# A change to a kernel

A Trainium2 kernel in raw Bass. Each change is traced through the code before it is run; then its result is given, and at the end why.

## The inputs

From the reference program:

~~~python
kernel_name = 'mk_macaron_d1_jaxref_r8_4f13b4'
~~~

The reference program's inputs, by name, type and shape:

~~~text
L0_attn_x: float32 [4, 1024, 128]
L0_attn_Wq: float32 [128, 128]
L0_attn_Wk: float32 [128, 128]
L0_attn_Wv: float32 [128, 128]
L0_attn_Wo: float32 [128, 128]
L0_attn_gamma: float32 [128]
L0_attn_beta: float32 [128]
L0_attn_Wg1: float32 [128, 8]
L0_attn_Wg2: float32 [8, 128]
L0_ffn_Wr: float32 [8, 128]
L0_ffn_br: float32 [8]
L0_ffn_W1: float32 [8, 512, 128]
L0_ffn_b1: float32 [8, 512]
L0_ffn_W2: float32 [8, 128, 512]
L0_ffn_b2: float32 [8, 128]
~~~

## The kernel

This version passes the check below. Parts that the changes do not touch are left out, as marked.

~~~python
from collections import namedtuple
from contextlib import ExitStack
import numpy as np
import concourse.bass as bass
from concourse import mybir
F32 = mybir.dt.float32
BF16 = mybir.dt.bfloat16
I32 = mybir.dt.int32
ALU = mybir.AluOpType
ACT = mybir.ActivationFunctionType
AX_X = mybir.AxisListType.X
P = 128
BATCH, SEQ, D = 4, 1024, 128
STEPS = SEQ // P
TOKEN_TILES = BATCH * STEPS
EXPERTS, FF = 8, 512
FB = FF // P
GROUPS = 2
GROUP_STEPS = STEPS // GROUPS
GROUP_TILES = TOKEN_TILES // GROUPS
SLOT_TILES = GROUP_TILES + EXPERTS - 1
LAYER_TILES = GROUPS * SLOT_TILES
# ... lines 23 to 25 left out
HEADS = 16
HD = D // HEADS
PAIRS = HEADS // 2
UH = HD * HD
UW = HEADS * UH
# ... lines 31 to 44 left out
SLOT_BUFS = 4
ROLL = 2 * SLOT_BUFS
BIAS_W = FF + D
def step(k, it=0):
    return Step(2 * it + k, it + k // 2, k % 2)
def slot(k, it=0):
    return Slot(ROLL * it + k, ROLL // SLOT_BUFS * it + k // SLOT_BUFS, k % SLOT_BUFS, k % 2)
def wait(eng, sem, value):
    if isinstance(value, int) and value <= 0:
        return
    eng.wait_ge(sem, value)
def rolled(eng, body, first, loop_from, loop_to, end, by=2, edge=lambda: None):
# ... lines 57 to 67 stand in the diff
    def __init__(self, eng, owner, most):
        self.eng, self.owner, self.most, self.regs = eng, owner, most, {}
    def forget(self):
# ... lines 71 to 77 left out
        self.eng, self.sem, self.k = eng, sem, 0
# ... lines 79 to 82 left out
def build(nc, x, w1t, bias, w2t, wrt, br, wqkv, wg1t, wg2, wo, gamma, beta, decay, const, out):
    with ExitStack() as ctx:
# ... lines 85 to 88 left out
        def sem(name):
            return ctx.enter_context(nc.semaphore(name))
# ... lines 91 to 93 left out
        res = sb("res", [P, TOKEN_TILES * D])
        normed = sb("normed", [P, TOKEN_TILES * D])
        w1_sb = sb("w1_sb", [P, EXPERTS * FF])
        w2_sb = sb("w2_sb", [P, EXPERTS * FF])
        biases = sb("biases", [P, EXPERTS * BIAS_W])
# ... lines 99 to 107 left out
        gb_sb = sb("gb_sb", [P, 2])
        upper_bf = sb("upper_bf", [P, P], BF16)
        ones_bf = sb("ones_bf", [P, P], BF16)
        xn = [sb(f"xn{i}", [P, BATCH * D]) for i in range(2)]
        xnT = [sb(f"xnT{i}", [P, BATCH * P]) for i in range(2)]
        rn = [sb(f"rn{i}", [P, BATCH * D]) for i in range(2)]
        rnT = [sb(f"rnT{i}", [P, BATCH * P]) for i in range(2)]
        qkv = [sb(f"qkv{i}", [P, BATCH * 3 * D]) for i in range(2)]
        gateT = [sb(f"gateT{i}", [P, BATCH * P]) for i in range(2)]
        outer_all = sb("outer_all", [P, 2 * BATCH * UW])
        outer = [outer_all[:, i * BATCH * UW:(i + 1) * BATCH * UW] for i in range(2)]
        zeros = outer_all[:, 0:SLOT_TILES * D]
        slot_y = outer_all[:, 0:LAYER_TILES * D]
# ... lines 121 to 124 left out
        o_all = sb("o_all", [P, BATCH * D])
        o_n = sb("o_n", [P, BATCH * D])
        o_nT = sb("o_nT", [P, BATCH * P])
        o_gT = sb("o_gT", [P, BATCH * P])
        carry = sb("carry", [P, BATCH * D])
# ... lines 130 to 137 stand in the diff
        total = sb("total", [P, GROUP_TILES * EXPERTS])
        upto = sb("upto", [P, GROUP_TILES * EXPERTS])
        place = sb("place", [P, GROUP_TILES * EXPERTS])
        pick = place
# ... lines 142 to 153 left out
        AHEAD, OUTPUT, ROUTED = 0, BATCH, 2 * BATCH
# ... lines 155 to 159 left out
        bank = [pb(f"bank{i}") for i in range(8)]
# ... lines 161 to 163 left out
        ident = cst("ident")
        per_batch = lambda ap, w=D: ap.rearrange("p (b d) -> p b d", b=BATCH)
        of_step = lambda t, s, w=BATCH * D: t[:, bass.ds(s.n * w, w)]
# ... lines 167 to 174 left out
        rn_done, rnT_ready, rnT_copied, rows_kept = sem("rn_done"), sem("rnT_ready"), sem("rnT_copied"), sem("rows_kept")
        logits_ready, logits_added = sem("logits_ready"), sem("logits_added")
        logits_added0 = [sem(f"logits_added0_{g}") for g in range(GROUPS)]
        ln_chain0 = [sem(f"ln_chain0_{g}") for g in range(GROUPS)]
        route_chain, onehot_ready, counts_ready, counts_read, slots_known, owners_known = (
            by_unit("route_chain"), by_unit("onehot_ready"), by_unit("counts_ready"), by_unit("counts_read"),
            by_unit("slots_known"), by_unit("owners_known"))
        rows_sorted, tokens_sorted, tokens_loaded = by_unit("rows_sorted"), by_unit("tokens_sorted"), by_unit("tokens_loaded")
        fetched = [sem(f"fetched{c}") for c in range(STEPS)]
        slot_loaded = [[sem(f"slot_loaded{l}_{b}") for b in range(SLOT_BUFS)] for l in range(LAYERS)]
        slotT_ready, slotT_copied, up_done, b1_added, hT_ready, hT_copied, down_done, b2_added = (
            by_layer("slotT_ready"), by_layer("slotT_copied"), by_layer("up_done"), by_layer("b1_added"),
            by_layer("hT_ready"), by_layer("hT_copied"), by_layer("down_done"), by_layer("b2_added"))
        y_stored = [sem(f"y_stored{g}") for g in range(GROUPS)]
        res_stored, y_scattered = sem("res_stored"), sem("y_scattered")
        ln_chain, ln_ready, xn_done, xnT_ready, xnT_copied = (
            sem("ln_chain"), sem("ln_ready"), sem("xn_done"), sem("xnT_ready"), sem("xnT_copied"))
        qkv_ready, qkv_done, gate_ready, gate_done = sem("qkv_ready"), sem("qkv_done"), sem("gate_ready"), sem("gate_done")
        outer_done, kd_done, qT_ready, qdT_done = sem("outer_done"), sem("kd_done"), sem("qT_ready"), sem("qdT_done")
        state_ready, qS_done, o_in_done = sem("state_ready"), sem("qS_done"), sem("o_in_done")
        inter_ready, o_done, delta_ready, delta_masked, carry_done = (
            sem("inter_ready"), sem("o_done"), sem("delta_ready"), sem("delta_masked"), sem("carry_done"))
        on_done, onT_ready, onT_copied, gated, wo_ready, res_done = (
# ... lines 198 to 210 stand in the diff
            x_v = x.rearrange("(b c p) d -> p c b d", b=BATCH, p=P)
            out_v = out.rearrange("(b c p) d -> p c b d", b=BATCH, p=P)
            res_v = res[:, :].rearrange("p (c b d) -> p c b d", c=STEPS, b=BATCH)
            for c in range(STEPS):
                sp.dma_start(res_v[:, c], x_v[:, c]).then_inc(x_loaded[c], 16)
            sp.wait_ge(zeroed, 1)
# ... lines 217 to 220 left out
            for g in range(GROUPS):
                sp.dma_start(slot_tokens[g].rearrange("(p t) o -> p (t o)", p=P),
                             token_of[:, 0:SLOT_TILES]).then_inc(tokens_cleared, 16)
            AHEAD_LOADS = 5
            def experts(l):
                def load(s, g):
                    wait(sp, slotT_ready[l], s.n - SLOT_BUFS + 1)
                    sp.dma_start(slot_x[s.buf], slots_in[g][bass.ds((s.n - g * SLOT_TILES) * P, P), :]).then_inc(slot_loaded[l][s.buf], 16)
                def store(t, g):
# ... lines 230 to 259 stand in the diff
        @block.gpsimd
        def _(pool):
            pool.memset(zeros, 0.0).then_inc(zeroed, 1)
            pool.memset(token_of[:, :], NO_TOKEN).then_inc(no_token, 1)
            pool.memset(carry[:, :], 0.0).then_inc(carry_done, 1)
            def sort_rows(u):
                pool.wait_ge(rows_kept, u * GROUP_STEPS + GROUP_STEPS)
# ... lines 267 to 269 left out
                for t in range(GROUP_TILES):
                    at = (u % GROUPS * GROUP_TILES + t) * D
# ... lines 272 to 274 left out
            def sort_tokens(u):
                pool.wait_ge(token_ready, 1)
                pool.wait_ge(tokens_cleared, 16 * GROUPS)
                for t in range(GROUP_TILES):
                    at = u % GROUPS * GROUP_TILES + t
                    pool.indirect_dma_start(
                        slot_tokens[u % GROUPS], bass.IndirectOffsetOnAxis(ap=slot_of[u][:, t:t + 1], axis=0),
                        token[:, at:at + 1], None).then_inc(tokens_sorted[u], 16)
            def fetch(g, first, end):
                pool.wait_ge(y_stored[g], 16 * SLOT_TILES)
                for t in range(first, end):
                    at = (g * GROUP_TILES + t) * D
                    pool.indirect_dma_start(
# ... lines 288 to 297 stand in the diff
                        None, bounds_check=BATCH * SEQ - 1, oob_is_err=False,
                        compute_op=ALU.add).then_inc(y_scattered, 16)
            def decay_keys(n):
                pool.wait_ge(qkv_done, BATCH * (n + 1))
                wait(pool, delta_ready, n - 1)
# ... lines 303 to 305 left out
            def update_carry(n):
                pool.wait_ge(carry_done, n + 1)
                pool.tensor_tensor(carry_aged[:, :], carry[:, :], cst("decay_c").to_broadcast([P, BATCH * D]),
                                   ALU.mult).then_inc(carry_aged_done, 1)
                pool.wait_ge(carry_aged_done, n + 1)
                pool.wait_ge(delta_masked, n + 1)
                pool.tensor_tensor(carry[:, :], carry_aged[:, :], carry_new[:, :], ALU.add).then_inc(carry_done, 1)
            def outer_products(n):
                par = n % 2
# ... lines 315 to 330 stand in the diff
            share = GROUP_TILES // 4
            for n in range(STEPS):
                if n == 0:
                    pool.wait_ge(y_stored[1], 16 * SLOT_TILES)
# ... lines 335 to 338 left out
                    update_carry(n - 1)
                if n + 1 < STEPS:
# ... lines 341 to 350 stand in the diff
            act.dma_start(wr_sb[:, :], wrt).then_inc(router_loaded, 16)
            act.dma_start(br_sb[:, :], br.partition_broadcast(P)).then_inc(router_loaded, 16)
            act.wait_ge(x_loaded[GROUP_STEPS - 1], 16)
            act.dma_start(w1_sb[:, :], w1t).then_inc(expert_w_loaded, 16)
            act.dma_start(biases[:, :], bias.partition_broadcast(P)).then_inc(expert_w_loaded, 16)
# ... lines 356 to 361 left out
            def normalise(dst, src, par, col, done):
                for b in range(BATCH):
                    nc.scalar.activation(dst[:, b * D:(b + 1) * D], src(b), ACT.Identity,
                                         bias=shift[par][:, col + b:col + b + 1],
                                         scale=rstd[par][:, col + b:col + b + 1]).then_inc(done, 1)
            res_tile = lambda s: lambda b: res[:, bass.ds(s.n * BATCH * D + b * D, D)]
            def route_copy(r, par, src):
                act.wait_ge(rnT_ready, r + 1)
                wait(act, logits_ready, r - 1)
                nc.scalar.activation(rnT[par][:, :], src[:, :], ACT.Copy).then_inc(rnT_copied, 1)
            def expert_pass(l):
# ... lines 373 to 395 stand in the diff
                    act.wait_ge(qkv_ready, BATCH * s.n + b + 1)
                    nc.scalar.activation(qkv[s.par][:, b * 3 * D:(b + 1) * 3 * D], bank[3 + b % 2][:, 0:3 * D],
                                         ACT.Silu).then_inc(qkv_done, 1)
            def gate_tanh(s):
# ... lines 400 to 432 stand in the diff
                    at = slice((r * BATCH + b) * D, (r * BATCH + b + 1) * D)
                    last = nc.scalar.activation(normed[:, at], res[:, at], ACT.Identity, bias=shift[1][:, t:t + 1],
                                                scale=rstd[1][:, t:t + 1])
                last.then_inc(rows_kept, 1)
            for r in range(GROUP_STEPS):
                route_copy(r, r % 2, bank[r % 2])
            act.wait_ge(ln_chain0[1], SMALL + 2)
# ... lines 440 to 453 left out
        def _(dve):
            def tile_stats(col, src, tiles=BATCH):
                for b in range(tiles):
                    last = nc.vector.bn_stats(st[:, col + b, :], src(b))
                return last
# ... lines 459 to 505 left out
            def add_router_bias(at, src, tiles, added):
                n = tiles * EXPERTS
                nc.vector.tensor_tensor(
                    logits[:, bass.ds(at, n)].rearrange("p (b e) -> p b e", e=EXPERTS),
                    src[:, 0:n].rearrange("p (b e) -> p b e", e=EXPERTS),
                    br_sb[:, :].unsqueeze(1).to_broadcast([P, tiles, EXPERTS]), ALU.add).then_inc(added, 1)
# ... lines 512 to 516 left out
            def route_choose(u):
                chain, g, n = chains[u], u % GROUPS, n_counts
                if u < GROUPS:
                    dve.wait_ge(logits_added0[g], 1)
                else:
                    dve.wait_ge(logits_added, (g + 1) * GROUP_STEPS)
                spread = lambda t: t[:, :].unsqueeze(2).to_broadcast([P, GROUP_TILES, EXPERTS])
                lg, pk = by_tile(logits[:, g * n:(g + 1) * n]), by_tile(pick[:, :])
                chain.link(nc.vector.tensor_reduce(best[:, :], lg, AX_X, ALU.max))
                chain.link(nc.vector.tensor_tensor(pk, lg, spread(best), ALU.is_equal))
                chain.link(nc.vector.tensor_tensor(pk, pk, cst("prefer").unsqueeze(1).to_broadcast(
                    [P, GROUP_TILES, EXPERTS]), ALU.mult))
                chain.link(nc.vector.tensor_reduce(best[:, :], pk, AX_X, ALU.max))
                chain.link(nc.vector.tensor_tensor(as_tile(onehot), pk, spread(best), ALU.is_equal))
# ... lines 531 to 538 stand in the diff
                chain.link(nc.vector.tensor_tensor_scan(upto[:, :], cst("not_first"), total[:, :], 0.0, ALU.mult, ALU.add))
                chain.link(nc.vector.tensor_scalar(tiles_e[:, :], by_expert(upto)[:, :, GROUP_TILES - 1], P / 2 - 0.5,
                                                   1.0 / P, ALU.add, ALU.mult))
                chain.link(nc.vector.tensor_scalar(tiles_e[:, :], tiles_e[:, :], ROUND, -ROUND, ALU.add, ALU.add))
                chain.link(nc.vector.tensor_tensor_scan(ends_e[:, :], cst("ones")[:, 0:EXPERTS], tiles_e[:, :], 0.0,
                                                        ALU.mult, ALU.add))
            def route_place(u):
                chain = chains[u]
                nc.vector.tensor_tensor(base_e[:, :], ends_e[:, :], tiles_e[:, :], ALU.subtract)
                chain.link(nc.vector.tensor_tensor(place[:, :], place[:, :], upto[:, :], ALU.add))
                chain.link(nc.vector.tensor_tensor(place[:, :], place[:, :], total[:, :], ALU.subtract))
                chain.link(nc.vector.scalar_tensor_tensor(out=by_expert(place), in0=base_e[:, :].unsqueeze(2).to_broadcast(
                    [P, EXPERTS, GROUP_TILES]), scalar=float(P), in1=by_expert(place), op0=ALU.mult, op1=ALU.add))
                chain.link(nc.vector.tensor_tensor(place[:, :], place[:, :], onehot[:, :], ALU.mult))
                chain.link(nc.vector.tensor_reduce(slot_of_f[:, :], as_tile(place), AX_X, ALU.add))
                nc.vector.tensor_copy(slot_of[u][:, :], slot_of_f[:, :]).then_inc(slots_known[u], 1)
            def route_owners(u):
# ... lines 556 to 564 left out
                nc.vector.tensor_scalar(owner[u // GROUPS][:, g * SLOT_TILES:(g + 1) * SLOT_TILES], owner_f[:, :], float(FF), None,
                                        ALU.mult).then_inc(owners_known[u], 1)
            def route(u):
                for part in (route_choose, route_read_counts, route_count, route_place, route_owners):
                    part(u)
            def expert_pass(l):
                experts = Experts(dve, owner_bias[l], (EXPERTS - 1) * BIAS_W)
# ... lines 572 to 599 stand in the diff
            def front(s):
                dve.wait_ge(qT_ready, s.n + 1)
                wait(dve, inter_ready, s.n - 1)
                nc.vector.tensor_tensor(per_batch(qdT[s.par][:, :]), per_batch(bank[5][:, :]),
                                        cst("decay_q").unsqueeze(1).to_broadcast([P, BATCH, P]),
                                        ALU.mult).then_inc(qdT_done, 1)
# ... lines 606 to 634 left out
            def gate(s):
                dve.wait_ge(onT_copied, s.n + 1)
                dve.wait_ge(gate_done, s.n + 1)
                wait(dve, wo_ready, s.n)
                nc.vector.scalar_tensor_tensor(out=o_gT[:, :], in0=gateT[s.par][:, :], scalar=1.0, in1=o_nT[:, :],
                                               op0=ALU.add, op1=ALU.mult).then_inc(gated, 1)
            def residual(s):
# ... lines 642 to 693 stand in the diff
            dve.wait_ge(router_loaded, 32)
            nc.vector.tensor_copy(token[:, :], cst("token")).then_inc(token_ready, 1)
# ... lines 696 to 698 left out
            for g in range(GROUPS):
                dve.wait_ge(logits_ready, (g + 1) * GROUP_STEPS)
# ... lines 701 to 703 left out
            b2_ = biases[:, :].rearrange("p (e w) -> p e w", e=EXPERTS)[:, :, FF:BIAS_W]
            nc.vector.tensor_scalar(b2_, b2_, 0.5, None, ALU.mult).then_inc(b2_halved, 1)
            dve.wait_ge(b2_halved, 1)
            dve.wait_ge(slots_cleared, 16 * GROUPS)
# ... lines 708 to 713 stand in the diff
        @block.tensor
        def _(pe):
            mm = nc.tensor.matmul
            def transpose4(dst, src, done):
                for b in range(BATCH):
                    last = nc.tensor.transpose(dst[:, b * P:(b + 1) * P], src(b), ident)
                last.then_inc(done, 1)
            def route_product(r, par, dst, at):
                pe.wait_ge(rnT_copied, r + 1)
                for b in range(BATCH):
                    last = mm(dst[:, at + b * EXPERTS:at + (b + 1) * EXPERTS], rnT[par][:, b * P:(b + 1) * P], wr_sb[:, :],
                              start=True, stop=True)
                last.then_inc(logits_ready, 1)
# ... lines 727 to 757 stand in the diff
                    if 0 <= k < LAYER_TILES:
# ... lines 759 to 782 stand in the diff
                pe.wait_ge(xnT_copied, s.n + 1)
                wait(pe, qkv_done, BATCH * s.n + b - 1)
                if b == 0:
                    wait(pe, onT_copied, s.n - 2)
                if b == 1:
                    wait(pe, logits_added, s.n - 4)
                mm(bank[3 + b % 2][:, 0:3 * D], xnT[s.par][:, b * P:(b + 1) * P], wqkv_sb[:, :],
                   start=True, stop=True).then_inc(qkv_ready, 1)
            def gate_product(s):
# ... lines 792 to 798 stand in the diff
                    u = outer[s.par][:, :].rearrange("p (b w) -> p b w", b=BATCH)[:, :, (2 * h + a) * UH:(2 * h + a + 1) * UH]
                    to = bank[h % 3][:, :].rearrange("p (b a w) -> p b a w", b=BATCH, a=2)[:, :, a, :]
                    last = mm(to, decay_sb[:, (2 * h + a) * P:(2 * h + a + 1) * P], u, start=True, stop=True)
                last.then_inc(state_ready, 1)
            def inter_product(s):
# ... lines 804 to 806 left out
                for b in range(BATCH):
                    last = mm(bank[7][:, b * D:(b + 1) * D], qdT[s.par][:, b * P:(b + 1) * P], carry[:, b * D:(b + 1) * D],
# ... lines 809 to 820 left out
            def out_transpose(s):
                pe.wait_ge(on_done, BATCH * (s.n + 1))
                wait(pe, onT_copied, s.n)
                transpose4(bank[3], lambda b: o_n[:, b * D:(b + 1) * D], onT_ready)
            def out_product(s):
                pe.wait_ge(gated, s.n + 1)
                pe.wait_ge(o_done, min(s.n + 2, STEPS))
                for b in range(BATCH):
                    last = mm(bank[7][:, b * D:(b + 1) * D], o_gT[:, b * P:(b + 1) * P], wo_sb[:, :], start=True, stop=True)
                last.then_inc(wo_ready, 1)
            def route_transpose(s):
                pe.wait_ge(rn_done, BATCH * (s.n + 1))
                wait(pe, logits_added, s.n)
                transpose4(bank[4], lambda b: rn[s.par][:, b * D:(b + 1) * D], rnT_ready)
# ... lines 835 to 864 left out
            for g in range(GROUPS):
                for k in range(GROUP_STEPS + 1):
                    r = g * GROUP_STEPS + k
                    if k < GROUP_STEPS:
                        pe.wait_ge(rows_kept, r + 1)
                        wait(pe, rnT_copied, r - 1)
                        transpose4(bank[r % 2], lambda b: normed[:, (r * BATCH + b) * D:(r * BATCH + b + 1) * D], rnT_ready)
                    if k >= 1:
                        route_product(r - 1, (r - 1) % 2, bank[4 + g], (k - 1) * BATCH * EXPERTS)
                if g == 0:
                    pe.wait_ge(bf_ready, 1)
# ... lines 876 to 889 stand in the diff
                    route_counts(2)
                    pe.wait_ge(counts_read[2], 1)
            expert_pass(1)
def head_slopes():
    start = 2.0 ** (-2.0 ** (-(np.log2(HEADS) - 3)))
# ... lines 895 to 946 left out
~~~

## The check

Each version is built for the chip and then run in the instruction-level simulator with its race detector on. The run must end, and the outputs must be finite and agree with the reference within bounds. A version can fail by a data race, a semaphore race, a deadlock, NaN or inf, wrong values, a read of memory that it has not written, or a refusal by the build. The simulator fills memory that was never written with NaN and refuses most reads of bytes that still belong to an earlier tile. The race detector takes semaphore waits and drains, with what follows from them, as order. Queue order serves between TensorE's matmuls and transposes, except in the row-tile case below; on another engine it does not order a compute instruction's write after an earlier compute instruction's read, whatever the distance. It also counts as data races, when nothing orders them, two engines on one PSUM bank and 32-partition quadrant, reads included; two matmuls from different row tiles of one tiling mode into one bank and quadrant; and two Pool instructions in which different Q7 cores both read or both write the same 16 partitions, the cores being counted from each operand's start partition. A wait on an engine's compute instruction covers its earlier compute instructions. Most reads of SBUF or PSUM bytes last written under another tensor's name are refused, padding included.

## Change 1, to the kernel above

~~~diff
--- before.py
+++ after.py
@@ -57,11 +57,12 @@
     rounds = (loop_to - loop_from) // by
     for k in range(first, loop_from):
         body(k)
-    with eng.Fori(0, rounds) as it:
+    if rounds:
+        with eng.Fori(0, rounds) as it:
+            edge()
+            for k in range(loop_from, loop_from + by):
+                body(k, it)
         edge()
-        for k in range(loop_from, loop_from + by):
-            body(k, it)
-    edge()
     for k in range(loop_from + rounds * by, end):
         body(k)
 class Experts:
@@ -130,8 +131,8 @@
         carry_new = sb("carry_new", [P, BATCH * D])
         carry_aged = sb("carry_aged", [P, BATCH * D])
         h_pre, h_T = kd, qdT
-        slot_x = [o_all[:, i * D:(i + 1) * D] for i in range(SLOT_BUFS)]
-        slotT = [o_n[:, i * D:(i + 1) * D] for i in range(2)]
+        slot_x = [carry_aged[:, i * D:(i + 1) * D] for i in range(SLOT_BUFS)]
+        slotT = [carry_new[:, i * D:(i + 1) * D] for i in range(2)]
         logits = sb("logits", [P, TOKEN_TILES * EXPERTS])
         onehot = sb("onehot", [P, GROUP_TILES * EXPERTS])
         onehot_bf = sb("onehot_bf", [P, GROUP_TILES * EXPERTS], BF16)
@@ -198,13 +199,28 @@
             sem("on_done"), sem("onT_ready"), sem("onT_copied"), sem("gated"),
             sem("wo_ready"), sem("res_done"))
         b2_halved, carry_aged_done = sem("b2_halved"), sem("carry_aged_done")
-        counts = lambda u: bank[6] if u == 2 else bank[7]
-        COUNTS_AT = 2
-        TURNS = range(-2, STEPS + 3)
+        first_outer_done = sem("first_outer_done")
+        TURNS = range(-1, STEPS)
+        ln_turn = lambda k: max(k + 1, 0)
+        LAST_RES_AT = 4
+        EARLY_SCATTERS = 8
         ROUTE_TURN = GROUP_STEPS - 1 + 3
-        FIRST_ROLL, SECOND_ROLL = 2 * SLOT_BUFS, SLOT_TILES - 3
-        PASS_EDGES = (FIRST_ROLL, FIRST_ROLL + ROLL, SECOND_ROLL, SECOND_ROLL + ROLL, LAYER_TILES - (LAYER_TILES - 1 - SECOND_ROLL) % ROLL - 1)
+        slotT_bank, up_bank, hT_bank, down_bank = bank[0], bank[1], bank[2], bank[5]
+        counts_bank = bank[6]
+        SECOND_ROLL = SLOT_TILES - 3
+        FIRST_ROLL = [2 * SLOT_BUFS, SECOND_ROLL]
+        ROLL_END = SECOND_ROLL + (LAYER_TILES - 1 - SECOND_ROLL) // ROLL * ROLL
+        pass_edges = lambda l: ([FIRST_ROLL[l] + ROLL] if l == 0 else []) + [FIRST_ROLL[l], SECOND_ROLL, SECOND_ROLL + ROLL, ROLL_END]
         SMALL = 11
+        def outer_product(eng, n, half, b):
+            w = HEADS // 2
+            at = b * 3 * D + half * w * HD
+            k_ = qkv[n % 2][:, at + D:at + D + w * HD].unsqueeze(2).to_broadcast([P, w * HD, HD])
+            v_ = (qkv[n % 2][:, at + 2 * D:at + 2 * D + w * HD].rearrange("p (h e) -> p h e", e=HD)
+                  .unsqueeze(2).to_broadcast([P, w, HD, HD]))
+            u_ = outer[n % 2][:, b * UW + half * w * UH:b * UW + (half + 1) * w * UH]
+            return eng.tensor_tensor(u_.rearrange("p (h d e) -> p h d e", d=HD, e=HD),
+                                     k_.rearrange("p (h d) e -> p h d e", d=HD), v_, ALU.mult)
         block = ctx.enter_context(nc.Block())
         @block.sync
         def _(sp):
@@ -230,30 +246,35 @@
                     sp.wait_ge(b2_added[l], t + 1)
                     sp.dma_start(slots_out[g][bass.ds((t - g * SLOT_TILES) * P, P), :],
                                  slot_y[:, bass.ds(t * D, D)]).then_inc(y_stored[g], 16)
-                def move(k, it=0):
-                    if k + AHEAD_LOADS < LAYER_TILES:
-                        load(slot(k + AHEAD_LOADS, it), int(k + AHEAD_LOADS >= SLOT_TILES))
-                    if l == 0:
-                        if k >= 0:
-                            store(slot(k, it).n, int(k >= SLOT_TILES))
                 def load_tokens(g):
                     u = GROUPS * l + g
                     sp.wait_ge(tokens_sorted[u], 16 * GROUP_TILES)
                     sp.dma_start(token_of[:, g * SLOT_TILES:(g + 1) * SLOT_TILES],
                                  slot_tokens[g].rearrange("(t p) o -> p (t o)", p=P),
                                  allow_slow_non_contiguous=True).then_inc(tokens_loaded[u], 16)
+                def move(k, it=0):
+                    if l == 1 and k == LAST_RES_AT:
+                        store_res(STEPS - 1)
+                        load_tokens(0)
+                    if k + AHEAD_LOADS < LAYER_TILES:
+                        load(slot(k + AHEAD_LOADS, it), int(k + AHEAD_LOADS >= SLOT_TILES))
+                    if l == 0:
+                        if k >= 0:
+                            store(slot(k, it).n, int(k >= SLOT_TILES))
                 sp.wait_ge(rows_sorted[GROUPS * l], 16 * GROUP_TILES)
-                rolled(sp, move, -AHEAD_LOADS, SLOT_BUFS, SLOT_TILES - AHEAD_LOADS, SLOT_TILES - AHEAD_LOADS, by=ROLL)
+                rolled(sp, move, -AHEAD_LOADS, SLOT_BUFS if l == 0 else SLOT_TILES - AHEAD_LOADS, SLOT_TILES - AHEAD_LOADS,
+                       SLOT_TILES - AHEAD_LOADS, by=ROLL)
                 sp.wait_ge(rows_sorted[GROUPS * l + 1], 16 * GROUP_TILES)
+                rolled(sp, move, SLOT_TILES - AHEAD_LOADS, SLOT_TILES, LAYER_TILES - AHEAD_LOADS, LAYER_TILES, by=ROLL)
                 if l == 1:
-                    for g in range(GROUPS):
-                        load_tokens(g)
-                rolled(sp, move, SLOT_TILES - AHEAD_LOADS, SLOT_TILES, LAYER_TILES - AHEAD_LOADS, LAYER_TILES, by=ROLL)
+                    load_tokens(1)
             experts(0)
-            for c in range(STEPS):
+            def store_res(c):
                 sp.wait_ge(res_done, c + 1)
                 sp.dma_start(out_v[:, c], res_v[:, c]).then_inc(res_stored, 16)
-            sp.wait_ge(on_done, BATCH * STEPS)
+            for c in range(STEPS - 1):
+                store_res(c)
+            sp.wait_ge(carry_done, STEPS)
             experts(1)
             sp.wait_ge(res_stored, 16 * STEPS)
             sp.wait_ge(y_scattered, 16 * LAYER_TILES)
@@ -288,10 +309,10 @@
                         res[:, at:at + D], None, slots_out[g],
                         bass.IndirectOffsetOnAxis(ap=slot_of[g][:, t:t + 1], axis=0),
                         compute_op=ALU.add).then_inc(fetched[g * GROUP_STEPS + t // BATCH], 16)
-            def scatter(g):
+            def scatter(g, first, end):
                 pool.wait_ge(res_stored, 16 * STEPS)
                 pool.wait_ge(tokens_loaded[GROUPS + g], 16)
-                for t in range(g * SLOT_TILES, (g + 1) * SLOT_TILES):
+                for t in range(first, end):
                     pool.wait_ge(b2_added[1], t + 1)
                     pool.indirect_dma_start(
                         out, bass.IndirectOffsetOnAxis(ap=token_of[:, t:t + 1], axis=0), slot_y[:, t * D:(t + 1) * D],
@@ -315,16 +336,10 @@
                 pool.wait_ge(qkv_done, BATCH * (n + 1))
                 wait(pool, state_ready, PAIRS * (n - 1))
                 for h in range(2):
-                    for b in range(BATCH):
-                        w = HEADS // 2
-                        at = b * 3 * D + h * w * HD
-                        k_ = qkv[par][:, at + D:at + D + w * HD].unsqueeze(2).to_broadcast([P, w * HD, HD])
-                        v_ = (qkv[par][:, at + 2 * D:at + 2 * D + w * HD].rearrange("p (h e) -> p h e", e=HD)
-                              .unsqueeze(2).to_broadcast([P, w, HD, HD]))
-                        u_ = outer[par][:, b * UW + h * w * UH:b * UW + (h + 1) * w * UH]
-                        last = pool.tensor_tensor(u_.rearrange("p (h d e) -> p h d e", d=HD, e=HD),
-                                                  k_.rearrange("p (h d) e -> p h d e", d=HD), v_, ALU.mult)
-                    last.then_inc(outer_done, 1)
+                    if n > 0 or h > 0:
+                        for b in range(BATCH):
+                            last = outer_product(pool, n, h, b)
+                        last.then_inc(outer_done, 1)
             sort_rows(0)
             sort_rows(1)
             fetch(0, 0, GROUP_TILES)
@@ -341,10 +356,11 @@
                     decay_keys(n)
             sort_rows(2)
             sort_tokens(2)
+            scatter(0, 0, EARLY_SCATTERS)
             sort_rows(3)
             sort_tokens(3)
-            for g in range(GROUPS):
-                scatter(g)
+            scatter(0, EARLY_SCATTERS, SLOT_TILES)
+            scatter(1, SLOT_TILES, LAYER_TILES)
         @block.scalar
         def _(act):
             act.dma_start(const_sb[:, :], const).then_inc(const_loaded, 16)
@@ -373,23 +389,34 @@
                 def slotT_copy(t, par):
                     act.wait_ge(slotT_ready[l], t + 1)
                     wait(act, up_done[l], t - 1)
-                    nc.scalar.activation(slotT[par], bank[par][:, 0:P], ACT.Copy).then_inc(slotT_copied[l], 1)
+                    nc.scalar.activation(slotT[par], slotT_bank[:, 0:P], ACT.Copy).then_inc(slotT_copied[l], 1)
                 def relu_copy(t, par):
                     act.wait_ge(hT_ready[l], t + 1)
                     wait(act, down_done[l], t - 1)
-                    nc.scalar.activation(h_T[par][:, :], bank[4 + par][:, :], ACT.Relu).then_inc(hT_copied[l], 1)
+                    nc.scalar.activation(h_T[par][:, :], hT_bank[:, :], ACT.Relu).then_inc(hT_copied[l], 1)
+                between = ({LAYER_TILES: first_ahead} if l == 0 else {
+                    1: lambda: route_copy(STEPS + 5, 1, bank[4]), 2: lambda: normalise_output(8),
+                    3: lambda: output_copy(8), 4: lambda: normalise_routed(8), 5: lambda: keep_rows(8),
+                    6: lambda: route_copy(STEPS + 6, 0, bank[4]), 9: lambda: normalise_routed(9),
+                    10: lambda: keep_rows(9), 11: lambda: route_copy(STEPS + 7, 1, bank[4])})
                 def copies(k, it=0):
+                    if k in between:
+                        between[k]()
                     if k < LAYER_TILES:
                         slotT_copy(2 * it + k, k % 2)
                     if k >= 2:
                         relu_copy(2 * it + k - 2, k % 2)
-                rolled(act, copies, 0, 4, LAYER_TILES, LAYER_TILES + 2)
+                if l == 1:
+                    act.wait_ge(carry_done, STEPS)
+                rolled(act, copies, 0, 4 if l == 0 else 12, LAYER_TILES, LAYER_TILES + 2)
             def attn_front(s):
                 act.wait_ge(xnT_ready, s.n + 1)
                 wait(act, gate_ready, s.n - 1)
                 nc.scalar.activation(xnT[s.par][:, :], bank[5][:, :], ACT.Copy).then_inc(xnT_copied, 1)
                 wait(act, qS_done, PAIRS * (s.n - 1))
-                wait(act, outer_done, 2 * (s.n - 1))
+                wait(act, outer_done, 2 * (s.n - 1) - 1)
+                if s.n == 2:
+                    act.wait_ge(first_outer_done, 1)
                 wait(act, kd_done, s.n - 1)
                 wait(act, delta_ready, s.n - 1)
                 for b in range(BATCH):
@@ -400,33 +427,48 @@
                 act.wait_ge(gate_ready, s.n + 1)
                 wait(act, gated, s.n - 1)
                 nc.scalar.activation(gateT[s.par][:, :], bank[6][:, :], ACT.Tanh, scale=0.5).then_inc(gate_done, 1)
+            def normalise_output(k):
+                act.wait_ge(ln_ready, ln_turn(k) + 1)
+                wait(act, onT_ready, k - 1)
+                normalise(o_n, lambda b: o_all[:, b * D:(b + 1) * D], k % 2, OUTPUT, on_done)
+            def output_copy(k):
+                act.wait_ge(onT_ready, k)
+                wait(act, gated, k - 1)
+                nc.scalar.activation(o_nT[:, :], bank[3][:, :], ACT.Identity, bias=gb_sb[:, 1:2],
+                                     scale=gb_sb[:, 0:1]).then_inc(onT_copied, 1)
+            def normalise_routed(k):
+                s = step(k - 2)
+                act.wait_ge(ln_ready, ln_turn(k) + 1)
+                wait(act, rnT_ready, STEPS + s.n - 1)
+                normalise(rn[s.par], res_tile(s), k % 2, ROUTED, rn_done)
+            def keep_rows(k):
+                s = step(k - 2)
+                act.wait_ge(rn_done, BATCH * (s.n + 1))
+                nc.scalar.activation(of_step(normed, s), rn[s.par][:, :], ACT.Copy).then_inc(rows_kept, 1)
+            def normalise_ahead(n, par, col):
+                wait(act, xnT_ready, n - 1)
+                normalise(xn[n % 2], res_tile(step(n)), par, col, xn_done)
+            def first_ahead():
+                act.wait_ge(ln_ready, 1)
+                normalise_ahead(0, 0, 0)
+                normalise_ahead(1, 0, BATCH)
             def attention(k):
-                here = step(k)
-                if 0 <= k + 1 < STEPS:
+                if k + 1 < STEPS:
                     attn_front(step(k + 1))
                 if 0 <= k - 3:
                     route_copy(STEPS + k - 3, step(k - 3).par, bank[4])
-                if 0 <= k < STEPS:
-                    gate_tanh(here)
-                if k - 2 < STEPS:
-                    act.wait_ge(ln_ready, k + 3)
-                if 0 <= k - 1 < STEPS:
-                    wait(act, onT_ready, k - 1)
-                    normalise(o_n, lambda b: o_all[:, b * D:(b + 1) * D], here.par, OUTPUT, on_done)
-                if k + 2 < STEPS:
-                    wait(act, xnT_ready, k + 1)
-                    normalise(xn[here.par], res_tile(step(k + 2)), here.par, AHEAD, xn_done)
-                if 0 <= k - 1 < STEPS:
-                    act.wait_ge(onT_ready, k)
-                    wait(act, gated, k - 1)
-                    nc.scalar.activation(o_nT[:, :], bank[3][:, :], ACT.Identity, bias=gb_sb[:, 1:2],
-                                         scale=gb_sb[:, 0:1]).then_inc(onT_copied, 1)
-                if 0 <= k - 2 < STEPS:
-                    s = step(k - 2)
-                    wait(act, rnT_ready, STEPS + s.n - 1)
-                    normalise(rn[s.par], res_tile(s), here.par, ROUTED, rn_done)
-                    act.wait_ge(rn_done, BATCH * (s.n + 1))
-                    nc.scalar.activation(of_step(normed, s), rn[s.par][:, :], ACT.Copy).then_inc(rows_kept, 1)
+                if k >= 0:
+                    gate_tanh(step(k))
+                    act.wait_ge(ln_ready, ln_turn(k) + 1)
+                if 0 <= k - 1:
+                    normalise_output(k)
+                if 0 <= k and k + 2 < STEPS:
+                    normalise_ahead(k + 2, k % 2, AHEAD)
+                if 0 <= k - 1:
+                    output_copy(k)
+                if 0 <= k - 2:
+                    normalise_routed(k)
+                    keep_rows(k)
             def normalise_step(r):
                 for b in range(BATCH):
                     t = (r - GROUP_STEPS) * BATCH + b
@@ -531,8 +573,8 @@
                 nc.vector.tensor_copy(onehot_bf[:, :], onehot[:, :]).then_inc(onehot_ready[u], 1)
             def route_read_counts(u):
                 dve.wait_ge(counts_ready[u], 1)
-                nc.vector.tensor_copy(place[:, :], counts(u)[:, 0:n_counts])
-                nc.vector.tensor_copy(total[:, :], counts(u)[:, n_counts:2 * n_counts]).then_inc(counts_read[u], 1)
+                nc.vector.tensor_copy(place[:, :], counts_bank[:, 0:n_counts])
+                nc.vector.tensor_copy(total[:, :], counts_bank[:, n_counts:2 * n_counts]).then_inc(counts_read[u], 1)
             def route_count(u):
                 chain = chains[u]
                 dve.wait_ge(counts_read[u], 1)
@@ -572,28 +614,38 @@
                 def add_b1(t, par, e):
                     dve.wait_ge(up_done[l], t + 1)
                     wait(dve, hT_ready[l], t - 1)
-                    nc.vector.tensor_tensor(h_pre[par][:, :], bank[2 + par][:, :], biases[:, bass.ds(e, FF)],
+                    nc.vector.tensor_tensor(h_pre[par][:, :], up_bank[:, :], biases[:, bass.ds(e, FF)],
                                             ALU.add).then_inc(b1_added[l], 1)
                 def add_b2(t, par, e):
                     dve.wait_ge(down_done[l], t + 1)
-                    nc.vector.scalar_tensor_tensor(out=slot_y[:, bass.ds(t * D, D)], in0=bank[6 + par][:, 0:D], scalar=0.5,
+                    nc.vector.scalar_tensor_tensor(out=slot_y[:, bass.ds(t * D, D)], in0=down_bank[:, 0:D], scalar=0.5,
                                                    in1=biases[:, bass.ds(e + FF, D)], op0=ALU.mult,
                                                    op1=ALU.add).then_inc(b2_added[l], 1)
+                both = (OUTPUT, ROUTED + BATCH)
+                if l == 0:
+                    chain_at = lambda first, end: lambda: turn_small(-2, first, end, 0, 2 * BATCH)
+                    between = {ROLL_END: first_stats, ROLL_END + 1: chain_at(0, 5), ROLL_END + 2: chain_at(5, SMALL + 1)}
+                else:
+                    between = {
+                        0: lambda: (output_stats(8), residual_stats(8), turn_small(8, 0, SMALL + 1, *both)),
+                        3: lambda: router_bias(5), 4: lambda: gate(step(7)), 6: lambda: residual_stats(9),
+                        7: lambda: (turn_small(9, 0, 6, ROUTED, ROUTED + BATCH), router_bias(6)),
+                        8: lambda: turn_small(9, 6, SMALL + 1, ROUTED, ROUTED + BATCH),
+                        13: lambda: (router_bias(7), route_choose(3)), 14: lambda: route_read_counts(3),
+                        15: lambda: route_count(3), 16: lambda: route_place(3), 17: lambda: route_owners(3)}
                 def sums(k, it=0):
-                    if l == 1 and k in between:
-                        between[k](3)
+                    if k in between:
+                        between[k]()
                     if k < LAYER_TILES:
                         s = slot(k, it)
                         add_b1(s.n, s.par, experts.of(s, k))
-                        if k + 1 < LAYER_TILES and k + 1 not in PASS_EDGES:
+                        if k + 1 < LAYER_TILES and k + 1 not in pass_edges(l):
                             experts.of(slot(k + 1, it), k + 1)
                     if k >= 2:
                         s = slot(k - 2, it)
                         add_b2(s.n, s.par, experts.of(s, k - 2))
-                between = {1: route_choose, COUNTS_AT + 1: route_read_counts, COUNTS_AT + 2: route_count,
-                           COUNTS_AT + 3: route_place, COUNTS_AT + 4: route_owners}
                 dve.wait_ge(owners_known[GROUPS * l], 1)
-                rolled(dve, sums, 0, FIRST_ROLL, SLOT_TILES, SLOT_TILES - 3, by=ROLL, edge=experts.forget)
+                rolled(dve, sums, 0, FIRST_ROLL[l], SLOT_TILES, SLOT_TILES - 3, by=ROLL, edge=experts.forget)
                 dve.wait_ge(owners_known[GROUPS * l + 1], 1)
                 rolled(dve, sums, SLOT_TILES - 3, SLOT_TILES - 3, LAYER_TILES - 1, LAYER_TILES + 2, by=ROLL,
                        edge=experts.forget)
@@ -642,52 +694,64 @@
                 dve.wait_ge(wo_ready, s.n + 1)
                 nc.vector.scalar_tensor_tensor(out=of_step(res, s), in0=bank[7][:, :], scalar=0.5, in1=of_step(res, s),
                                                op0=ALU.mult, op1=ALU.add).then_inc(res_done, 1)
+            res_tile = lambda s: lambda b: res[:, (s * BATCH + b) * D:(s * BATCH + b + 1) * D]
+            def first_stats():
+                for c in range(2):
+                    dve.wait_ge(fetched[c], 16 * BATCH)
+                    last = tile_stats(c * BATCH, res_tile(c))
+                last.then_inc(ln_chain, 1)
+            def turn_small(k, first, end, lo, hi):
+                for i in range(first, end):
+                    small(i, lo, hi, k % 2, ln_chain, ln_turn(k) * (SMALL + 1), ln_ready)
+            def output_stats(k):
+                dve.wait_ge(o_done, k)
+                return tile_stats(OUTPUT, lambda b: o_all[:, b * D:(b + 1) * D])
+            def residual_stats(k):
+                residual(step(k - 2))
+                dve.wait_ge(res_done, k - 1)
+                tile_stats(ROUTED, res_tile(k - 2)).then_inc(ln_chain, 1)
+            def router_bias(s):
+                dve.wait_ge(logits_ready, STEPS + s + 1)
+                add_router_bias(s * BATCH * EXPERTS, bank[4], BATCH, logits_added)
+            def first_outer():
+                dve.wait_ge(qkv_done, BATCH)
+                for b in range(BATCH):
+                    last = outer_product(nc.vector, 0, 0, b)
+                last.then_inc(first_outer_done, 1)
             def attention(k):
                 here = step(k)
-                res_tile = lambda s: lambda b: res[:, (s * BATCH + b) * D:(s * BATCH + b + 1) * D]
-                cols, last = [], None
-                if k + 2 < STEPS:
-                    dve.wait_ge(fetched[k + 2], 16 * BATCH)
-                    last = tile_stats(AHEAD, res_tile(k + 2))
-                    cols.append(AHEAD)
-                if 0 <= k - 1 < STEPS:
-                    dve.wait_ge(o_done, k)
-                    last = tile_stats(OUTPUT, lambda b: o_all[:, b * D:(b + 1) * D])
-                    cols.append(OUTPUT)
-                if 0 <= k < STEPS:
+                if k >= 0:
+                    cols = []
+                    if k + 2 < STEPS:
+                        dve.wait_ge(fetched[k + 2], 16 * BATCH)
+                        last = tile_stats(AHEAD, res_tile(k + 2))
+                        cols.append(AHEAD)
+                    if 0 <= k - 1:
+                        last = output_stats(k)
+                        cols.append(OUTPUT)
                     times_q(here, 0)
-                if 0 <= k - 2 < STEPS:
-                    residual(step(k - 2))
-                    dve.wait_ge(res_done, k - 1)
-                    last = tile_stats(ROUTED, res_tile(k - 2))
-                    cols.append(ROUTED)
-                todo = ()
-                if cols:
-                    last.then_inc(ln_chain, 1)
-                    todo = iter(range(SMALL + 1))
+                    if 0 <= k - 2:
+                        residual_stats(k)
+                        cols.append(ROUTED)
+                    else:
+                        last.then_inc(ln_chain, 1)
                     lo, hi = min(cols), max(cols) + BATCH
-                def small_steps(count):
-                    for _, i in zip(range(count), todo):
-                        small(i, lo, hi, here.par, ln_chain, (k + 2) * (SMALL + 1), ln_ready)
-                if 0 <= k < STEPS:
                     for h in range(PAIRS):
-                        small_steps(1)
+                        turn_small(k, 2 * h, min(2 * h + 1, SMALL + 1), lo, hi)
                         if h + 1 < PAIRS:
                             times_q(here, h + 1)
-                        small_steps(1)
+                        turn_small(k, 2 * h + 1, min(2 * h + 2, SMALL + 1), lo, hi)
                         sum_d(here, h)
-                small_steps(SMALL + 1)
-                if 0 <= k + 1 < STEPS:
+                if k + 1 < STEPS:
                     front(step(k + 1))
-                if 0 <= k < STEPS:
+                if 0 <= k:
                     if k + 1 < STEPS:
                         mask_delta(here)
                     join(here)
-                if 0 <= k - 1 < STEPS:
+                if 0 <= k - 1:
                     gate(step(k - 1))
                 if 0 <= k - 3:
-                    dve.wait_ge(logits_ready, STEPS + k - 2)
-                    add_router_bias((k - 3) * BATCH * EXPERTS, bank[4], BATCH, logits_added)
+                    router_bias(k - 3)
             dve.wait_ge(const_loaded, 16)
             nc.vector.tensor_copy(upper_bf[:, :], cst("upper"))
             nc.vector.tensor_copy(ones_bf[:, :], cst("ones")).then_inc(bf_ready, 1)
@@ -708,6 +772,8 @@
             expert_pass(0)
             for k in TURNS:
                 attention(k)
+                if k == -1:
+                    first_outer()
                 if k == ROUTE_TURN:
                     route(2)
             expert_pass(1)
@@ -727,31 +793,31 @@
             def route_counts(u):
                 pe.wait_ge(onehot_ready[u], 1)
                 n = GROUP_TILES * EXPERTS
-                mm(counts(u)[:, 0:n], upper_bf[:, :], onehot_bf[:, :], start=True, stop=True)
-                mm(counts(u)[:, n:2 * n], ones_bf[:, :], onehot_bf[:, :], start=True, stop=True).then_inc(counts_ready[u], 1)
+                mm(counts_bank[:, 0:n], upper_bf[:, :], onehot_bf[:, :], start=True, stop=True)
+                mm(counts_bank[:, n:2 * n], ones_bf[:, :], onehot_bf[:, :], start=True, stop=True).then_inc(counts_ready[u], 1)
             def expert_pass(l):
                 experts = Experts(pe, owner[l], (EXPERTS - 1) * FF)
                 def slot_transpose(s):
                     pe.wait_ge(slot_loaded[l][s.buf], 16 * (s.round + 1))
-                    wait(pe, slotT_copied[l], s.n - 1)
-                    nc.tensor.transpose(bank[s.par][:, 0:P], slot_x[s.buf], ident).then_inc(slotT_ready[l], 1)
+                    wait(pe, slotT_copied[l], s.n)
+                    nc.tensor.transpose(slotT_bank[:, 0:P], slot_x[s.buf], ident).then_inc(slotT_ready[l], 1)
                 def up(s, e):
                     pe.wait_ge(slotT_copied[l], s.n + 1)
-                    wait(pe, b1_added[l], s.n - 1)
-                    mm(bank[2 + s.par][:, :], slotT[s.par], w1_sb[:, bass.ds(e, FF)],
+                    wait(pe, b1_added[l], s.n)
+                    mm(up_bank[:, :], slotT[s.par], w1_sb[:, bass.ds(e, FF)],
                        start=True, stop=True).then_inc(up_done[l], 1)
                 def h_transpose(s):
                     pe.wait_ge(b1_added[l], s.n + 1)
-                    wait(pe, hT_copied[l], s.n - 1)
+                    wait(pe, hT_copied[l], s.n)
                     for f in range(FB):
-                        last = nc.tensor.transpose(bank[4 + s.par][:, f * P:(f + 1) * P],
+                        last = nc.tensor.transpose(hT_bank[:, f * P:(f + 1) * P],
                                                    h_pre[s.par][:, f * P:(f + 1) * P], ident)
                     last.then_inc(hT_ready[l], 1)
                 def down(s, e):
                     pe.wait_ge(hT_copied[l], s.n + 1)
-                    wait(pe, b2_added[l], s.n - 1)
+                    wait(pe, b2_added[l], s.n)
                     for f in range(FB):
-                        last = mm(bank[6 + s.par][:, 0:D], h_T[s.par][:, f * P:(f + 1) * P],
+                        last = mm(down_bank[:, 0:D], h_T[s.par][:, f * P:(f + 1) * P],
                                   w2_sb[:, bass.ds(e + f * D, D)], start=(f == 0), stop=(f == FB - 1))
                     last.then_inc(down_done[l], 1)
                 def stages(k, it=0):
@@ -759,24 +825,32 @@
                         up(slot(k, it), experts.of(slot(k, it), k))
                     if 0 <= k - 2:
                         e_down = experts.of(slot(k - 2, it), k - 2)
-                    if k + 1 < LAYER_TILES and k + 1 not in PASS_EDGES:
+                    if k + 1 < LAYER_TILES and k + 1 not in pass_edges(l):
                         experts.of(slot(k + 1, it), k + 1)
                     if 0 <= k - 1 < LAYER_TILES:
                         h_transpose(slot(k - 1, it))
                     if k + 1 < LAYER_TILES:
                         slot_transpose(slot(k + 1, it))
-                    if l == 1 and k == COUNTS_AT + 1:
-                        pe.wait_ge(counts_read[3], 1)
                     if 0 <= k - 2:
                         down(slot(k - 2, it), e_down)
-                    if l == 1 and k == COUNTS_AT:
-                        route_counts(3)
+                    if l == 1 and k in between:
+                        between[k]()
+                route = lambda s: route_product(STEPS + s, s % 2, bank[4], 0)
+                between = {
+                    -1: lambda: (out_product(step(6)), route_transpose(step(5))), 1: lambda: route(5),
+                    2: lambda: out_transpose(step(7)), 5: lambda: (out_product(step(7)), route_transpose(step(6))),
+                    6: lambda: route(6), 10: lambda: route_transpose(step(7)), 11: lambda: route(7),
+                    13: lambda: route_counts(3)}
+                if l == 1:
+                    pe.wait_ge(qS_done, STEPS * PAIRS)
                 pe.wait_ge(owners_known[GROUPS * l], 1)
-                rolled(pe, stages, -1, FIRST_ROLL, SLOT_TILES, SLOT_TILES - 3, by=ROLL, edge=experts.forget)
+                rolled(pe, stages, -1, FIRST_ROLL[l], SLOT_TILES, SLOT_TILES - 3, by=ROLL, edge=experts.forget)
                 pe.wait_ge(owners_known[GROUPS * l + 1], 1)
                 rolled(pe, stages, SLOT_TILES - 3, SLOT_TILES - 3, LAYER_TILES - 1, LAYER_TILES + 2, by=ROLL, edge=experts.forget)
             def norm_transpose(s):
                 pe.wait_ge(xn_done, BATCH * (s.n + 1))
+                if s.n == 0:
+                    pe.wait_ge(b2_added[0], LAYER_TILES)
                 wait(pe, qdT_done, s.n)
                 transpose4(bank[5], lambda b: xn[s.par][:, b * D:(b + 1) * D], xnT_ready)
             def project(s, b):
@@ -792,7 +866,10 @@
                 wait(pe, delta_masked, s.n)
                 mm(bank[6][:, :], wg_sb[:, :], xnT[s.par][:, :], start=True, stop=True).then_inc(gate_ready, 1)
             def state_product(s, h):
-                pe.wait_ge(outer_done, 2 * s.n + 1 + h // (PAIRS // 2))
+                if s.n == 0 and h == 0:
+                    pe.wait_ge(first_outer_done, 1)
+                if s.n > 0 or h >= PAIRS // 2:
+                    pe.wait_ge(outer_done, 2 * s.n + h // (PAIRS // 2))
                 before = PAIRS * s.n + h - 3 if h >= 3 else PAIRS * (s.n - 1) + 6 + h if h < 2 else PAIRS * (s.n - 1) + 5
                 wait(pe, qS_done, before + 1)
                 for a in range(2):
@@ -876,14 +953,13 @@
                     route_counts(0)
             pe.wait_ge(counts_read[0], 1)
             route_counts(1)
-            pe.wait_ge(counts_read[1], 1)
             pe.wait_ge(attn_w_loaded, 16 * 6)
             mm(bank[7][:, 0:D], wg1_sb[:, :], wg2_sb[:, :], start=True, stop=True).then_inc(wg_ready, 1)
             pe.wait_ge(expert_w_loaded, 48)
             pe.wait_ge(wg_copied, 1)
             expert_pass(0)
             pe.wait_ge(decay_loaded, 16)
-            for k in TURNS[1:]:
+            for k in TURNS:
                 attention(k)
                 if k == ROUTE_TURN:
                     pe.wait_ge(delta_masked, k + 1)
~~~

### Trace

1. Hunks in order.
 - `rolled`: no loop when `rounds` is 0.
 - `slot_x` moves from `o_all` to `carry_aged`, and `slotT` from `o_n` to `carry_new`.
 - `first_outer_done`, `ln_turn`, new `TURNS`, the pass banks (0, 1, 2, 5), `counts_bank` (6), `pass_edges` and a shared `outer_product` are added.
 - SP: `store_res(7)` and `load_tokens(0)` go into pass 1 at k=4, and the gate becomes `carry_done >= 8`.
 - Pool: `scatter` is split, and `outer_products(0)` loses half 0.
 - ACT: single banks and `between` tables; the attention tail moves into pass 1.
 - DVE: single banks and `between` tables; `first_stats` moves into pass 0; `first_outer` writes half 0 of `outer[0]` after turn -1.
 - PE: single banks with waits one slot tighter, tail work in pass 1, `state_product` on the new semaphore, and no `counts_read[1]` wait.

2. Roll arithmetic. GROUP_TILES is 16, SLOT_TILES 23, LAYER_TILES 46, SECOND_ROLL 20, and ROLL_END = 20 + 25//8*8 = 44. Pass 0 on PE and DVE: first roll 8..15, one round, then 16..19; second roll from 20 to 43 in 3 rounds, then 44..47. Edges are 16, 8, 20, 28, 44, which match. Pass 1: first roll (23-20)//8 = 0 rounds, bodies up to 19. All PE and DVE `between` keys for l=1 are at most 17, so none falls in a rolled body. ACT rolls from 12 in pass 1 with keys up to 11, and from 4 to 46 in pass 0 with key 46. Closed.

3. Single PSUM banks. `slot_transpose(s)` waits `slotT_copied >= s.n`, so slot s-1 has been copied before bank 0 is rewritten. `up` waits `b1_added >= s.n`, `h_transpose` waits `hT_copied >= s.n`, and `down` waits `b2_added >= s.n`. Each covers the last reader of its bank. In pass 1 PE first waits `qS_done >= 64`, which frees banks 0 to 2. Bank 5's last reader is `front(7)` on DVE, earlier than `add_b1`, whose increment `h_transpose` and hence `down` needs. Closed.

4. Bank 6 for counts. `route_counts(1)` follows `counts_read[0]`. The product after it writes bank 7, so the removed wait guarded nothing there now. `route_counts(3)` waits `onehot_ready[3]`, which DVE signals after `gate(step(7))` at k=4 waited `gate_done >= 8`. The tanh read of bank 6 is therefore over. Closed.

5. The new aliases. `carry_done` is 1 from the memset plus 7 updates (n=0..6), so 8 is reachable and `carry_done >= 8` covers the last reads of both buffers. SP and ACT both wait for it before pass 1 writes. After pass 0, Pool has waited `y_stored[1]` before `update_carry(0)`, so `carry_aged` is free. DVE has waited the last `down_done` before `mask_delta`, so `carry_new` is free too. Closed.

6. Can the tail in pass 1 deadlock? PE at k=-1 runs `out_product(6)`, which needs `gated` 7 and `o_done` 8, both from DVE turn 7. DVE at k=0 then gets `wo_ready` 7 and gives `ln_ready` 9. ACT at k=2 normalises before `slotT_copy(2)`. PE at k=2 needs `slotT_copied` 3 and then gives `onT_ready` 8. ACT at k=3 copies it, DVE at k=4 gates, PE at k=5 multiplies, and DVE at k=6 adds the residual. SP stops at k=4 for `res_done` 8, with loads up to slot 8 already issued; DVE reaches k=6 without slot 9. Pool's early scatter needs `b2_added` up to 8, all within group 0's slots. No cycle is seen.

7. Statistics chain. `ln_turn(-2)` is 0 and `ln_turn(0)` is 1. `first_ahead` reads parity 0, columns 0..7. Turn 0 rewrites that parity after DVE waited `qkv_done >= 4` in `first_outer`, and ACT increments that after both normalisations. Closed as far as the printed lines go.

8. `first_outer` is the first DVE write into `outer_all`, outside Pool's waits. Which bytes? UH = 64, UW = 1024, and half 0 is 512 columns:
 - b=0: columns 0..511
 - b=1: 1024..1535
 - b=2: 2048..2559
 - b=3: 3072..3583
 `slot_y = outer_all[:, 0:LAYER_TILES * D]` puts slot t at columns 128t. So b=3 overwrites slots 24, 25, 26 and 27, which belong to group 1 (slots 23..45).

9. Who still reads those bytes? SP's `sp.dma_start(slots_out[g]..., slot_y[:, bass.ds(t * D, D)]).then_inc(y_stored[g], 16)` reads slots 24..27 and signals `y_stored[1]`. Does DVE know of its completion?
 - `first_outer` waits only `qkv_done >= 4`.
 - That needs `xnT_copied`, `xnT_ready` and `xn_done`, which come from `ln_ready` after `fetched[0]` and `fetched[1]`.
 - Those fetches follow `pool.wait_ge(y_stored[0], 16 * SLOT_TILES)`, which covers slots 0..22 only. This orders b=0..2 (at most column 2559, slot 19), but not b=3.

10. Does another path carry `y_stored[1]`? Pool first waits for it at n=0 of its step loop, after `fetch(0, 0, GROUP_TILES)`. The old `outer_products(0)` sat behind that wait. The new PE wait `b2_added[0] >= LAYER_TILES` in `norm_transpose(0)` shows that DVE wrote the slots, not that the stores have read them. SP's later `slot_loaded` completions come from other DMAs. The Trainium skill's DMA page says completion is not FIFO per issuing engine, and that only the full count, not an intermediate value, shows that a DMA's data has all landed. So those do not order the stores either. `qT_ready`, waited for in `front(0)`, comes from PE and the same projected data. The PE wait `decay_loaded >= 16` rests on a load whose issue is left out, and no printed line ties it to `y_stored[1]`.

11. The remaining half. Pool's h=1 at n=0 stays behind `y_stored[1]`. `state_product(0, 0)` waits `first_outer_done`, and h=4 waits `outer_done >= 1`. For s=1, h=0 it waits `outer_done >= 2`; Pool's increments are 1 at step 0 and 2, 3 at step 1, so this is consistent. ACT's `2 * (s.n - 1) - 1` equals 1 at s=1, where qkv[1] has no old reader in any case. At s=2 it is 1, with `first_outer_done` covering the DVE read of qkv[0]. Closed.

12. Weighing. Space, bank use, roll edges and the tail order hold. The finding is a write-after-read hazard in SBUF: DVE's b=3 product at columns 3072..3583 against the four group 1 stores. On timing the stores will probably have finished, so values would likely survive. The race detector asks for a semaphore path, however, and none is printed. The forecast is a data race there; the doubt is an ordering carried by an omitted line.

Verdict before the run: it fails with a data race (chance of passing: 21 in 100).

### Result

The version deadlocked.

~~~text
DeadlockException: Deadlock detected!
simulate(): machine quiescent with 20 timeline(s) still parked — deadlock:
  core 0 I-1027: parked on SemWait { wait: SyncWait { sync_type: semaphore, id: 201, ant_name: Some("res_stored"), wait_mode: sem_ge_imm, wait_value: Some(128), wait_reg: None }, receive_overhead_ns: 8 }
  core 0 I-1733: parked on SemWait { wait: SyncWait { sync_type: semaphore, id: 184, ant_name: Some("slotT_ready1"), wait_mode: sem_ge_imm, wait_value: Some(1), wait_reg: None }, receive_overhead_ns: 8 }
  core 0 I-3832: parked on SemWait { wait: SyncWait { sync_type: semaphore, id: 228, ant_name: Some("wo_ready"), wait_mode: sem_ge_imm, wait_value: Some(7), wait_reg: None }, receive_overhead_ns: 7 }
[cut]
~~~

## Trying a fix

The printed waits fit three engines. Pool's `scatter(0, 0, EARLY_SCATTERS)` wants `res_stored` 128, ACT's `slotT_copy(0)` wants `slotT_ready1` 1, and DVE's `residual(step(6))`, now at k=0 of pass 1, wants `wo_ready` 7. The rest is cut. SP runs `store_res` for c=0..6 before `experts(1)`, and c=6 needs `res_done` 7 from that residual. PE's `out_product(step(6))` follows `slot_transpose` of slot 0 at k=-1, which needs SP's first load. Hence the cycle SP, PE, DVE, SP. The change moved residual 6 into the pass but only store 7. The repair can issue the first loads before waiting for `res_done` 7. Store 6 can join store 7 at `LAST_RES_AT`, where loads up to slot 8 are already issued; this keeps the tail's overlap.

~~~diff
--- before.py
+++ after.py
@@ -255,4 +255,5 @@
                 def move(k, it=0):
                     if l == 1 and k == LAST_RES_AT:
+                        store_res(STEPS - 2)
                         store_res(STEPS - 1)
                         load_tokens(0)
@@ -273,5 +274,5 @@
                 sp.wait_ge(res_done, c + 1)
                 sp.dma_start(out_v[:, c], res_v[:, c]).then_inc(res_stored, 16)
-            for c in range(STEPS - 1):
+            for c in range(STEPS - 2):
                 store_res(c)
             sp.wait_ge(carry_done, STEPS)
~~~

Before `experts(1)` SP now needs only `res_done` 6, given in DVE turn 7. Slots 0 to 8 load before SP stops at k=4, and DVE's k=6 needs no later slot. All eight stores still raise `res_stored` to 128. The race feared in steps 8 to 10 is likely closed: later SP loads on the same rings finish after the stores' reads, and PE waits for those loads. A hidden race in the moved tail remains the main risk. Chance of passing: 77 in 100.

The patched version passed the check.

The run confirms the cycle and its cure; the patched version was not run on a chip. The patch cures the fault and keeps the moved tail. It gives up one early issue: store 6 now follows `carry_done` 8 and SP's first nine loads, though the cycle asks only that slot 0's load be issued first. Before `experts(1)` SP waits for `carry_done` 8 as well as `res_done` 6. Both hunks ran together. The race argument, marked likely, was not isolated. No other printed place needs mending.

## Why change 1 failed

The deciding rule comes from the code: a queue blocked at a wait does not reach its later instructions. So a wait placed before a phase can only be met by work that does not need this queue inside that phase.

Before the change the residual of step 6 ran in the turns ahead of pass 1. It and the product that feeds it needed no load of that pass, so SP could finish its stores first.

The skill page on hangs lists unsatisfiable dependencies as a cause, so a chip would hang as well.

The trace in hindsight. The verdict of failure was right, but its kind was wrong. Step 6 asked the right question but began SP's part at k=4, as if SP had already entered `experts(1)`. It also took `out_product(6)` without the `slot_transpose` ahead of it in `stages(-1)`. So "No cycle is seen" was false, and so was step 12's statement that the tail order holds.

Two numbers were wrong. `turn_small(8, ...)` brings `ln_ready` to 10, not 9. In step 11, `2 * (s.n - 1) - 1` is -1 at s=1 and is 1 at s=2. Step 8 called `first_outer` the first DVE write into `outer_all`, but `add_b2` writes `slot_y`, which lies there, during pass 0.

Steps 8 to 10 and 12 forecast a race between `first_outer` and the stores of slots 24 to 27. The patched version keeps those lines and passed. Step 10 dismissed the later loads too soon. Within one ring a later packet's write comes after an earlier packet's read. SP issues loads of slots 33 to 45 after those stores, with the same 128 partitions, so likely on the same rings. PE waits for those loads, and `norm_transpose(0)` waits for the whole pass. That stores need not complete in order does not undo this, since only their reads matter here.

To carry over. When work that feeds a semaphore moves into a later phase, list every wait on that semaphore by value. Check that each queue issues what the moved work needs before it waits for its result.
